# A change to a kernel

A Trainium2 kernel in raw Bass. Each change is traced through the code before it is run; then its result is given, and at the end why.

## The inputs

The reference program's inputs, by name, type and shape:

~~~text
L0_attn_x: float32 [4, 1024, 128]
L0_attn_slope_rate: float32 [8, 1, 1]
L0_attn_qkvu_w: float32 [512, 128]
L0_attn_qkvu_b: float32 [512]
L0_attn_out_w: float32 [128, 128]
L0_attn_out_b: float32 [128]
L0_attn_theta: float32 [8, 1, 16]
L0_ffn_wqkv: float32 [2, 128, 1536]
L0_ffn_q_scale: float32 [2, 64]
L0_ffn_k_scale: float32 [2, 64]
L0_ffn_wo: float32 [2, 512, 128]
L0_ffn_ln_g: float32 [2, 128]
L0_ffn_ln_b: float32 [2, 128]
L0_ffn_w1: float32 [2, 128, 682]
L0_ffn_b1: float32 [2, 682]
L0_ffn_w2: float32 [2, 341, 128]
L0_ffn_b2: float32 [2, 128]
L1_attn_wave_w: float32 [16, 128]
L1_attn_wave_b: float32 [16]
L1_attn_kernel_w: float32 [512, 128]
L1_attn_kernel_b: float32 [512]
L1_attn_out_w: float32 [128, 128]
L1_ffn_gate_w: float32 [128, 8]
L1_ffn_gate_b: float32 [8]
L1_ffn_w1: float32 [8, 128, 128]
L1_ffn_b1: float32 [8, 128]
L1_ffn_w2: float32 [8, 128, 128]
L1_ffn_b2: float32 [8, 128]
L1_ffn_w3: float32 [8, 128, 128]
L1_ffn_b3: float32 [8, 128]
~~~

## The kernel

This version passes the check below. Parts that the changes do not touch are left out, as marked.

~~~python
import math
from contextlib import ExitStack
import concourse.bass as bass
from concourse import mybir
F32 = mybir.dt.float32
BF16 = mybir.dt.bfloat16
I32 = mybir.dt.int32
U32 = mybir.dt.uint32
ALU = mybir.AluOpType
ACT = mybir.ActivationFunctionType
AXX = mybir.AxisListType.X
P = 128
B, N, D = 4, 1024, 128
T = N // P
BLK = 512
J = N // BLK
TB = BLK // P
LN_EPS = 1e-5
H, HD = 8, 16
G = 2
RMS_EPS = 1e-6
TWO_PI_HI, TWO_PI_MID, TWO_PI_LO = 6.28125, 0.0019350051879882812, 3.0199159819e-07
PI_IN = 3.1415925
ROUND = 12582912.0
LAYERS, HB, DH, WIN = 2, 8, 64, 64
INNER = HB * DH
PAIRS = HB // 2
HID = int(D * 4 * 2 / 3)
FB = -(-HID // P)
FW = [min(P, HID - P * i) for i in range(FB)]
HALF = P // 2
MASKED = -1e30
S, KS = 33, 64
CW = 2 * H + H * S
SC = 3
NCH = S // SC
CHUNKS = T * NCH
BCH = TB * NCH
GB = 5
LAG = 2
AHEAD_CHUNKS = 9
HALF_TABLE = 2 * NCH - 1
E_ = 8
EARLY = B - 1
def ap3(tensor_ap, dims):
    return bass.AP(tensor=tensor_ap.tensor, offset=tensor_ap.offset, ap=[tensor_ap.ap[0]] + [list(d) for d in dims])
def plan(steps):
    where, nxt, turns = {}, {}, {}
    for part_, b, what, *a in steps:
        for key, pool in KEYS[part_][what](*a):
            i = nxt.get(pool, 0)
            bank = pool[i % len(pool)]
            nxt[pool] = i + 1
            where[(b, *key)] = (bank, turns.get(bank, 0))
            turns[bank] = turns.get(bank, 0) + 1
    return where, turns
PROJ, SCORE, TURN, CB = ("pa", "pb"), ("sc",), ("ta", "tb"), ("c0", "c1")
PERIOD = 29.0
OPENING, LATE_OPENING, TAIL_AT = 7.0, 4.0, 22.0
SECOND_LAYER = 9.0
AT = {
# ... lines 62 to 65 left out
DENSE = (0.5, 0.59, 0.8)
HEAD_AT, GATHER_AT, GATHER_END = 20.8, 22.8, 44.0
NEXT_AT, NEXT_GATHER, NEXT_END = 17.3, 18.98, 20.78
SUM_LAG = 0.4
NORMS = (0, 1, 2, 3, 4, 6, 5, 7)
def norm_steps(m):
    return [("mean", m), ("var", m)]
def feed_forward_steps(l, j):
    return norm_steps(2 + 2 * l + j) + [("ff", l, j, f) for f in range(FB)] + [("down", l, j)]
def opening_steps():
    steps = [("zero",), ("xT",)] + [("kq", i) for i in range(2 * J * G)] + [("vu",), ("kt",), ("u",), ("KV",), ("E", 0), ("E", 1), ("heads", 0), ("E", 2), ("heads", 1)]
    steps += [("square", 0), ("E", 3), ("heads", 2), ("rms", 0), ("heads", 3), ("y", 0), ("square", 1), ("ao", 0), ("rms", 1), ("mean", 0), ("y", 1), ("var", 0), ("ao", 1)]
    return steps + [("mean", 1), ("shift", 0, 0), ("var", 1), ("shift", 0, 1)]
# ... lines 79 to 81 left out
    for i, step in enumerate(opening):
# ... lines 83 to 88 left out
        for what, phase in at.items():
# ... lines 90 to 106 left out
    for i, step in enumerate(steps[:HEAD]):
        out.append((NEXT_AT + (NEXT_GATHER - NEXT_AT) * i / HEAD, step))
    for i, step in enumerate(late):
# ... lines 110 to 119 left out
def schedule(e):
    out = []
    for b in range(B):
        out += [(PERIOD * b + time, ("first", b, *step)) for time, step in first_times(e)]
        out += [(PERIOD * b + time, ("second", b, *step)) for time, step in second_times() if b < B - 1 or time < TAIL_AT]
    return [step for _, step in sorted(out, key=lambda x: x[0])] + tail_steps()
def when(what, *a):
    if what == "w":
        return NCH * (a[0] - 1) + NCH // 2
    return BCH * (a[0] + 1) - 1 if what in ("cT", "co") else a[0]
def second_head(j):
    return [("x2t", j)] + [("wk", t) for t in range(TB * j, TB * (j + 1))] + [("pos", j)]
# ... lines 132 to 138 left out
        if n >= LAG:
            steps.append(("acc", n - LAG))
            if (n - LAG + 1) % BCH == 0:
                j = (n - LAG) // BCH
                steps += [("cT", j), ("co", j)]
        if n == HALF_TABLE - GB:
            steps += second_head(1)
    return steps
HEAD = 2 + TB + 1
CLEAR = 12
QE = E_ * EARLY * J
QL = QE + E_
QA = QL + E_
def expert_part(q):
    if q < QE:
        e, k = divmod(q, EARLY * J)
        return e, k // J, k % J
    return (q - QE) % E_, EARLY, (q - QE) // E_
def gating_steps(m):
    return [("x3T", m, j) for j in range(J)] + [("lg", m, j) for j in range(J)] + [("soft", m), ("rank", m), ("iT", m)]
def moe_steps(q0, q1, stages):
    out = []
    for q in range(q0, q1 + len(stages) - 1):
        for lag, what in enumerate(stages):
            if q0 <= q - lag < q1:
                out.append((what, q - lag))
    return out
def merge(main, side):
    out, done = [], 0
    for i, step in enumerate(main):
        out.append(step)
        while done < len(side) and (done + 1) * len(main) <= (i + 1) * len(side):
            out.append(side[done])
            done += 1
    return out + side[done:]
def tail_steps():
    late = second_head(1)
    done = {step for time, step in second_times() if time < TAIL_AT}
    second = [("second", B - 1, *x) for x in late + [x for x in second_steps() if x not in late] if x not in done]
    beside = [s for m in range(EARLY) for s in gating_steps(m)] + moe_steps(0, QE, ("h1", "h2", "y", "vs"))
    beside += [("x3T", EARLY, 0), ("lg", EARLY, 0)] + moe_steps(QE, QL, ("h1", "h2", "y"))
    last = moe_steps(QL, QA, ("h1", "h2", "y"))
    behind = [("x3T", EARLY, 1), ("lg", EARLY, 1)] + last[:3] + [("soft", EARLY), ("rank", EARLY)] + last[3:]
    behind += [("vs", q) for q in range(QE, QA)] + [("iT", EARLY)]
    h = len([x for x in late if x not in done])
    k = len(second) - CLEAR
    return second[:h] + merge(second[h:k], [("moe", B, *x) for x in beside]) + second[k:] + [("moe", B, *x) for x in behind]
FIRST_KEYS = {
    "xT": lambda: [(("xT", j), PROJ) for j in range(J)],
    "kq": lambda i: [(("kq", i), PROJ)],
    "zero": lambda: [],
    "vu": lambda: [(("vu", j), PROJ) for j in range(J)],
    "u": lambda: [(("u", j), PROJ) for j in range(J)],
# ... lines 192 to 214 left out
SECOND_KEYS = {
# ... lines 216 to 219 left out
    "co": lambda j: [(("co", j), ("c1",))],
}
MOE_BANKS = ("pa", "pb", "ta", "tb")
FINAL = ("c0", "c1", "pa", "pb", "ta", "tb", "c0", "c1")
MOE_KEYS = {
    "soft": lambda m: [(("pT", m), MOE_BANKS)],
    "rank": lambda m: [],
    "iT": lambda m: [(("iT", m, j), MOE_BANKS) for j in range(J)],
    **{k: (lambda k: lambda *i: [((k, *i), MOE_BANKS)])(k) for k in ("x3T", "lg", "h1", "h2", "y")},
    "vs": lambda q: [],
}
KEYS = {"first": FIRST_KEYS, "second": SECOND_KEYS, "moe": MOE_KEYS}
def build(nc, A):
    where, turns = plan(schedule("pe"))
    with ExitStack() as ctx:
        def sb(name, shape, dt=F32):
            return ctx.enter_context(nc.sbuf_tensor(name, shape, dt))
        psum = {n: ctx.enter_context(nc.psum_tensor(n, [P, BLK], F32)) for n in ("pa", "pb", "ta", "tb", "c0", "c1")}
        psum["sc"] = ctx.enter_context(nc.psum_tensor("sc", [P, 2, BLK], F32))
# ... lines 239 to 269 left out
        def col(i, rows=P):
            return cols[0:rows, i:i + 1]
# ... lines 272 to 279 left out
        keyT = sb("keyT", [P, 2, 2, PAIRS, HALF])
# ... lines 281 to 283 left out
        SIZE_A, SIZE_C = 11264, 9632
# ... lines 285 to 287 left out
        def part(which, *shape):
            n = 1
            for s in shape:
                n *= s
            at = used[which]
            used[which] = at + n
            v = (pool_c if which == "c" else pool_a)[:, at:at + n]
            if len(shape) == 1:
                return v
            names = " ".join(f"d{i}" for i in range(len(shape)))
            return v.rearrange(f"p ({names}) -> p {names}", **{f"d{i}": s for i, s in enumerate(shape)})
# ... lines 299 to 305 left out
        KV = part("a", T, D)
# ... lines 307 to 316 left out
        PT = part("b", 2, PAIRS, 2, P)
# ... lines 318 to 343 left out
        x3 = x2tok
# ... lines 345 to 347 left out
        prT, wt = (gates[:, k].rearrange("p m (t e) -> p m t e", t=T) for k in (2, 3))
        fin = pool_c[:, 0:B * N].rearrange("p (t d) -> p t d", d=D)
# ... lines 350 to 352 left out
        frs, fnb, ftmp = few[:, 8:10, :], few[:, 10, :], few[:, 11, :]
        x3T = pool_a[:, 5 * N:9 * N].rearrange("p (m n) -> p m n", m=B)
# ... lines 355 to 360 left out
        vm = vmix.rearrange("p a h d -> p (a h d)")
        def ys(q):
            if QE <= q < QL:
                return ys8[:, q - QE, :]
            return csy[:, (q - QL) % 4, :] if q >= QL + 4 else ys4[:, (q - QL if q >= QL else q) % 4, :]
        def indT(m, at, n):
            return (vm[0:E_] if m == EARLY else wq[0:E_, N * m:N * (m + 1)])[:, at:at + n]
        mw = rot.rearrange("p l t a w c -> p l (t a w c)").rearrange("p l (e i d) -> p (l e) i d", i=4, d=D)
        rk1 = lnc[:, 0, :].rearrange("p (t e f) -> p t e f", t=T, e=E_)
        rk2 = lnc[:, 1, :].rearrange("p (t e f) -> p t e f", t=T, e=E_)
        def lgS(m):
            return (x1, xb)[m % 2][0:E_, 1:1 + N]
        vacc = sb("vacc", [P, E_])
        v8 = sb("v8", [E_, D])
        assert max(used["a"], used["b"]) <= SIZE_A and used["c"] <= SIZE_C, used
        posr = pool_c[:, 0:N]
        ang = pool_c[:, N:3 * N].rearrange("p (g n) -> p g n", g=G)
        kk = pool_c[:, 3 * N:5 * N].rearrange("p (g n) -> p g n", g=G)
        rbase = pool_c[:, 5 * N:7 * N].rearrange("p (t c) -> p t c", t=T)
        qkscale = pool_c[:, 7 * N:7 * N + 512].rearrange("p (l c) -> p l c", l=LAYERS)
        tri = pool_c[:, 8 * N:8 * N + P]
        table = nc.dram_tensor("rows_of_x2", (N + 1, 2 * D), F32, kind="Internal").ap()
        x3_dram = nc.dram_tensor("x3_of_all", (B * N, D), F32, kind="Internal").ap()
        PER = {
            "x_loaded": 16, "a_rot": 8, "a_scan": 16, "a_state": 2, "a_zero": 1, "a_att": 1, "a_square": 2, "a_rstd": 2, "a_y": 3,
            "a_ln_square": 2, "a_ln_rstd": 2, "a_ln_out": 2, "ln_square": 6, "ln_rstd": 6, "ln_out": 6,
            "b_shift": 8, "b_square": 32, "b_ss": 32, "b_rn": 32, "b_cos": 16, "b_sin": 32, "b_qk": 16,
            "b_max": 16, "b_recip": 16, "b_mix0": 256, "b_mix1": 256, "b_newton": 48, "c_newton": 8, "f_shift": 9, "f_edge": 1, "f_hn": 4, "f_res": 2,
            "c_silu": 2, "c_act": 4, "c_pos": 26, "c_w": T, "c_table0": 48, "c_table1": 48, "c_prod": CHUNKS, "c_acc": CHUNKS - J,
            **{f"c_gather{i}": 16 * SC * -(-(CHUNKS - i) // GB) for i in range(GB)},
            "c_z": 2, "c_bn": 16, "c_rstd": 4, "c_x3": 8, "c_saved0": 16, "c_saved1": 16,
        }
        SEM = {n: ctx.enter_context(nc.semaphore(n)) for n in PER}
        MOE = {n: ctx.enter_context(nc.semaphore(f"d_{n}")) for n in ("x3", "max", "exp", "rank", "relu", "experts", "sum")}
        filled = {n: ctx.enter_context(nc.semaphore(f"{n}_filled")) for n in psum}
        drained = {n: ctx.enter_context(nc.semaphore(f"{n}_drained")) for n in psum}
        loaded0 = ctx.enter_context(nc.semaphore("first_weights_loaded"))
        loaded = ctx.enter_context(nc.semaphore("weights_loaded"))
        setup = {n: ctx.enter_context(nc.semaphore(f"setup_{n}")) for n in ("dve", "act", "pool", "ready")}
        last = {n: ctx.enter_context(nc.semaphore(f"final_{n}")) for n in ("filled", "vacc", "turned", "v8", "bn", "rstd", "newton", "out_a", "out_v", "stored")}
        def reach(eng, sem, value):
            if not isinstance(value, int) or value > 0:
                eng.wait_ge(sem, value)
                if not isinstance(value, int) and eng in (nc.gpsimd, nc.sync):
                    apart(eng)
        def apart(eng):
            eng.nop(nofuse=True)
        def norm(name, m):
            return ("a_" if m < 2 else "") + "ln_" + name, NORMS.index(m) - (0 if m < 2 else 2)
        def wait_norm(eng, name, m, b):
            sem, n = norm(name, m)
            wait(eng, sem, b, n + 1)
        def wait(eng, name, b, n):
            reach(eng, SEM[name], b * PER[name] + n)
        def wait_filled(eng, key, b):
            if b < 0:
                return
            bank, n = where[(b, *key)]
            reach(eng, filled[bank], n + 1)
            return psum[bank]
        def wait_drained(eng, key, b):
            if b >= 0:
                bank, n = where[(b, *key)]
                reach(eng, drained[bank], n + 1)
        def wait_free(eng, key, b):
            bank, n = where[(b, *key)]
            reach(eng, drained[bank], n)
            return psum[bank]
        def full(key, b):
            return filled[where[(b, *key)][0]]
        def empty(key, b):
            return drained[where[(b, *key)][0]]
        def moe_filled(eng, *key):
            return wait_filled(eng, key, B)
        def moe_drained(eng, *key):
            wait_drained(eng, key, B)
        def moe_free(eng, *key):
            return wait_free(eng, key, B)
        def moe_full(*key):
            return full(key, B)
        def moe_empty(*key):
            return empty(key, B)
        def run(eng, first, second, moe, order="pe"):
            for part_, b, *s in schedule(order):
                if part_ == "first":
                    first(b, *s)
                elif part_ == "second":
                    second(b, *s)
                else:
                    moe(*s)
        def chunk_added(eng, b, n):
            if n % BCH == BCH - 1:
                wait_filled(eng, ("sum", n // BCH), b)
            else:
                wait(eng, "c_acc", b, n + 1 - n // BCH)
        def attention_half(eng, b, j):
            if j:
                return wait_filled(eng, ("att",), b)[:, j, :]
            wait(eng, "a_att", b, 1)
            return psum["sc"][:, 0, :]
        def gel(l, j, f):
            return (lnc, lnq)[f % 2][:, (2 + 2 * l + j) % 2, :]
# ... lines 463 to 465 left out
        def at_start(b):
            return isinstance(b, int) and b == 0
        block = ctx.enter_context(nc.Block())
        @block.sync
        def _(sp):
            sp.wait_ge(setup["ready"], 1)
            def first(b, what, *a):
                if what == "xT" and not at_start(b):
                    wait(sp, "a_y", b - 1, 3)
                    sp.dma_start(xtok[:], A["batch"](A["x"], b)).then_inc(SEM["x_loaded"], 16)
                elif what == "v":
                    l, n = a
                    wait_drained(sp, ("vp", l, n), b)
                    i = T * l + n
                    for rows, at in ((slice(0, HALF), i % 3), (slice(HALF, P), (i + 1) % 3)):
                        sp.dma_start(vmix[rows, at], vring[rows, n % 2]).then_inc(SEM[f"b_mix{n % 2}"], 16)
            def second(b, what, *a):
                if what == "x2t":
                    j, = a
                    wait_drained(sp, ("x2t", j), b)
                    wait(sp, "c_prod", b, 0)
                    landed, half = SEM[f"c_table{j}"], x2tok[:, TB * j:TB * (j + 1), :]
                    rows = table[:, D:2 * D]
                    sp.dma_start(table[1 + BLK * j:1 + BLK * (j + 1), 0:D].rearrange("(t p) d -> p t d", p=P), half).then_inc(landed, 16)
                    sp.dma_start(rows[BLK * j:BLK * (j + 1)].rearrange("(t p) d -> p t d", p=P), half).then_inc(landed, 16)
                    if j == 0:
                        sp.dma_start(table[0:1, 0:D], x2tok[0:1, 0, :]).then_inc(landed, 16)
                    else:
                        sp.dma_start(rows[N:N + 1], x2tok[P - 1:P, T - 1, :]).then_inc(landed, 16)
                elif what == "co":
                    j, = a
                    wait(sp, "c_x3", b, TB * (j + 1))
                    sp.dma_start(A["batch"](A["flat"](x3_dram), b)[:, TB * j:TB * (j + 1), :], x3[:, TB * j:TB * (j + 1), :]).then_inc(SEM[f"c_saved{j}"], 16)
            def load_x3(m):
                for j in range(J):
                    sp.wait_ge(SEM[f"c_saved{j}"], 16 * (m + 1))
                if m:
                    moe_filled(sp, "x3T", m - 1, J - 1)
                else:
                    wait(sp, "a_y", B - 1, 3)
                sp.dma_start(xtok[:], A["batch"](x3_dram, m)).then_inc(MOE["x3"], 16)
            def moe(what, *a):
                if what == "x3T" and a == (0, 0):
                    load_x3(0)
                    wait(sp, "b_qk", B - 1, LAYERS * T)
                    for e in range(E_):
                        sp.dma_start(mw[:, e, 0:3, :], A["experts"][e]).then_inc(MOE["experts"], 16)
                        sp.dma_start(mw[:, e, 3, :], A["everywhere"](A["b3"], D * e, D)).then_inc(MOE["experts"], 16)
                elif what == "x3T" and a[1] == J - 1 and a[0] + 1 < EARLY:
                    load_x3(a[0] + 1)
            for dst, src in weight_loads[:n_first]:
                sp.dma_start(dst, src).then_inc(loaded0, 16)
            sp.dma_start(xtok[:], A["batch"](A["x"], 0)).then_inc(SEM["x_loaded"], 16)
            for dst, src in weight_loads[n_first:]:
                sp.dma_start(dst, src).then_inc(loaded, 16)
            run(sp, first, second, moe)
            for i in range(B * J):
                sp.wait_ge(last["out_v" if i % 2 else "out_a"], TB * (i // 2 + 1))
                sp.dma_start(A["outv"](i), fin[:, TB * i:TB * (i + 1), :]).then_inc(last["stored"], 16)
            for j in range(J):
                sp.wait_ge(SEM[f"c_saved{j}"], 16 * B)
            sp.wait_ge(last["stored"], 16 * B * J)
        @block.gpsimd
        def _(pool):
            pool.sem_inc(setup["ready"], 1)
            nc.gpsimd.memset(x1[:, 0:1], 0.0)
            nc.gpsimd.memset(xb[:, 0:1], 0.0)
            nc.gpsimd.memset(xm[:, 0:1], 0.0)
            nc.gpsimd.memset(keyT[:], 0.0)
            nc.gpsimd.memset(none[:], 0.0)
            nc.gpsimd.memset(vmix[:], 0.0)
            nc.gpsimd.memset(vacc[:], 0.0)
            nc.gpsimd.memset(meanw[:], 1.0 / D).then_inc(setup["pool"], 1)
            pool.wait_ge(setup["pool"], 1)
            def first(b, what, *a):
                if what == "zero":
                    wait_filled(pool, ("O", LAYERS - 1, T - 1), b - 1)
                    nc.gpsimd.memset(vp[:], 0.0).then_inc(SEM["a_zero"], 1)
            def gather(b, n):
                if n == 0:
                    wait(pool, "c_table0", b, 48)
                if n % BCH == 0:
                    wait(pool, "c_pos", b, 13 * (n // BCH + 1))
                if n == HALF_TABLE:
                    wait(pool, "c_table1", b, 48)
                if n >= GB:
                    chunk_added(pool, b, n - GB)
                else:
                    chunk_added(pool, b - 1, CHUNKS - 1 - (CHUNKS - 1 - n) % GB)
                t, c = divmod(n, NCH)
                for s in range(SC):
                    pool.indirect_dma_start(
                        gat[:, n % GB, s, :], None, table,
                        bass.IndirectOffsetOnAxis(ap=idx[:, t, SC * c + s:SC * c + s + 1], axis=0),
                    ).then_inc(SEM[f"c_gather{n % GB}"], 16)
            def second(b, what, *a):
                if what == "pos" and a[0] == 0:
                    for n in range(GB - 1):
                        gather(b, n)
                elif what == "w":
                    t, = a
                    wait(pool, "c_pos", b, 13 * (t // TB + 1))
                    wait(pool, "c_prod", b - (t < 2), NCH * (t - 1 + (T if t < 2 else 0)))
                    for c in range(2):
                        ins = nc.gpsimd.tensor_tensor(
                            wlh[:, t % 2, :, c, :], ap3(wk[:, t, 2 * H:], [[1, S], [S, H]]),
                            ap3(frac[:, S * t:, c], [[2, S], [0, H]]), ALU.mult)
                    ins.then_inc(SEM["c_w"], 1)
                elif what == "g":
                    n = a[0] + GB - 1
                    if n < CHUNKS:
                        gather(b, n)
            def moe(what, *a):
                pass
            run(pool, first, second, moe)
        @block.scalar
        def _(act):
            act.wait_ge(setup["ready"], 1)
            act.wait_ge(loaded0, 16 * n_first)
            def angles():
                act.wait_ge(setup["dve"], 8)
                for g in range(G):
                    nc.scalar.activation(csT[:, g, :], ang[:, g, :], ACT.Sin).then_inc(setup["act"], 1)
            def decays():
                act.wait_ge(loaded, 16 * n_loads)
                for h in range(H):
                    nc.scalar.activation(emask[:, h % 4, h // 4, :], tri, ACT.Exp, scale=slope[:, h:h + 1])
                nc.scalar.activation(es[:], slope_c[:], ACT.Exp).then_inc(setup["act"], 1)
            def log_exp():
                nc.scalar.preload_act_table_set("natural_log_exp_and_others")
            def copy_out(key, dst, b, view=None):
                src = wait_filled(act, key, b)
                nc.scalar.copy(dst, src[:, :] if view is None else view(src)).then_inc(empty(key, b), 1)
            def tiles(n):
                return lambda s: s[:, :].rearrange("p (a b) -> p a b", a=n)
# ... lines 601 to 723 left out
            def moe(what, *a):
# ... lines 725 to 728 left out
                elif what == "lg":
                    m, j = a
                    src = moe_filled(act, "lg", m, j)
                    if j == 0 and m >= 2:
                        moe_filled(act, "pT", m - 2)
                    nc.scalar.activation(lgS(m)[:, BLK * j:BLK * (j + 1)], src[0:E_, :], ACT.Identity, bias=gb[:]).then_inc(moe_empty("lg", m, j), 1)
                elif what == "soft":
                    m, = a
                    act.wait_ge(MOE["max"], 3 * m + 1)
                    nc.scalar.activation(lgS(m), lgS(m), ACT.Exp, bias=lgs[:, m, 0:1], accum_out=lgs[:, m, 1:2]).then_inc(MOE["exp"], 1)
                elif what == "iT":
                    m, = a
                    for j in range(J):
                        src = moe_filled(act, "iT", m, j)
                        nc.scalar.copy(indT(m, BLK * j, BLK), src[0:E_, :]).then_inc(moe_empty("iT", m, j), 1)
                elif what == "h1":
                    q, = a
                    src = moe_filled(act, "h1", q)
                    nc.scalar.activation(h1s[:, q % 2, :], src[:, :], ACT.Relu, bias=col(C1 + expert_part(q)[0])).then_inc(moe_empty("h1", q), 1)
                elif what == "h2":
                    q, = a
                    src = moe_filled(act, "h2", q)
                    nc.scalar.activation(h2s[:, q % 2, :], src[:, :], ACT.Relu, bias=col(C2 + expert_part(q)[0])).then_inc(moe_empty("h2", q), 1)
                elif what == "y":
                    q, = a
                    moe_drained(act, "y", q)
                    nc.scalar.activation(ys(q), ys(q), ACT.Relu).then_inc(MOE["relu"], 1)
            def token_rstd(sem, stats, logs, at):
                ts = slice(at, at + TB)
                stats()
                nc.scalar.activation(rst[:, 0, ts], mv[:, ts, 1], ACT.Ln, bias=col(EPS)).then_inc(sem, 1)
                logs()
                nc.scalar.activation(rst[:, 1, ts], rst[:, 0, ts], ACT.Exp, scale=-0.5).then_inc(sem, 1)
            run(act, first, second, moe, "act")
            for g in range(B):
                ts = slice(T * g, T * (g + 1))
                act.wait_ge(last["bn"], 2 * T * (g + 1))
                nc.scalar.activation(frs[:, 0, ts], fmv[:, ts, 1], ACT.Ln, bias=col(EPS)).then_inc(last["rstd"], 1)
                act.wait_ge(last["rstd"], 2 * g + 1)
                nc.scalar.activation(frs[:, 1, ts], frs[:, 0, ts], ACT.Exp, scale=-0.5).then_inc(last["rstd"], 1)
                act.wait_ge(last["newton"], 5 * (g + 1))
                for t in range(TB):
                    i = T * g + t
                    nc.scalar.activation(fin[:, i, :], psum[FINAL[2 * g]][:, P * t:P * (t + 1)], ACT.Identity, bias=fnb[:, i:i + 1],
                                         scale=frs[:, 1, i:i + 1]).then_inc(last["out_a"], 1)
        @block.vector
        def _(dve):
            V = nc.vector
            dve.wait_ge(setup["ready"], 1)
            dve.wait_ge(loaded0, 16 * n_first)
            for g in range(G):
                V.tensor_scalar(ang[:, g, :], posr, col(TH + g), None, ALU.mult)
            V.tensor_copy(identb[:], ident[:]).then_inc(setup["dve"], 1)
# ... lines 782 to 790 left out
            dve.wait_ge(setup["dve"], 7)
            V.tensor_scalar(ang[:, :, :], ang[:, :, :], -PI_IN, None, ALU.max).then_inc(setup["dve"], 1)
            def shift(dst, src, j, sem):
                V.tensor_copy(dst[0:64], src[0:64, 1 + BLK * j:1 + BLK * (j + 1)]).then_inc(SEM[sem], 1)
                V.tensor_copy(dst[64:P], src[64:P, BLK * j:BLK * (j + 1)]).then_inc(SEM[sem], 1)
            def block_of(x, j):
                return x[:, 1 + BLK * j:1 + BLK * (j + 1)]
            def polish(r, x, t, sem, done):
                V.scalar_tensor_tensor(t, x, -0.5, r, ALU.mult, ALU.mult).then_inc(sem, 1)
                done(1)
                V.tensor_tensor(t, t, r, ALU.mult).then_inc(sem, 1)
                done(2)
                V.scalar_tensor_tensor(r, t, 1.5, r, ALU.add, ALU.mult).then_inc(sem, 1)
                done(3)
# ... lines 805 to 966 left out
            def normalize(b, l, t):
                i = T * l + t
                wait(dve, "b_rn", b, 2 * i + 2)
                polish(ssq[:, t % 2, 1, :], ssq[:, t % 2, 0, :], newt[:, 0:16], SEM["b_newton"], lambda k: wait(dve, "b_newton", b, 3 * i + k))
                for w, key in enumerate((("qp", l, t), ("kp", l, t))):
                    src = wait_filled(dve, key, b)
                    V.tensor_tensor(qn[:, w], src[:, :].rearrange("p (h d) -> p h d", h=HB),
                                    ap3(ssq[:, t % 2, 1, HB * w:HB * (w + 1)], [[1, HB], [0, DH]]), ALU.mult).then_inc(empty(key, b), 1)
# ... lines 975 to 988 left out
            def token_polish(at, sem, done):
                ts = slice(at, at + TB)
                V.tensor_scalar(rst[:, 0, ts], mv[:, ts, 1], LN_EPS, None, ALU.add).then_inc(sem, 1)
                done(1)
                polish(rst[:, 1, ts], rst[:, 0, ts], newt[:, 0:TB], sem, lambda k: done(1 + k))
            def second(b, what, *a):
# ... lines 995 to 1010 left out
                elif what == "co":
# ... lines 1012 to 1024 left out
                    for t in range(TB * j, TB * (j + 1)):
                        V.tensor_scalar(x3[:, t, :], zc[:, t % TB, :], mv[:, t, 0:1], rst[:, 1, t:t + 1], ALU.subtract, ALU.mult).then_inc(SEM["c_x3"], 1)
            def moe(what, *a):
                if what == "soft":
                    m, = a
                    moe_drained(dve, "lg", m, J - 1)
                    V.tensor_reduce(lgs[:, m, 0:1], lgS(m), AXX, ALU.max, negate=True).then_inc(MOE["max"], 1)
                    dve.wait_ge(MOE["exp"], m + 1)
                    V.reciprocal(lgs[:, m, 2:3], lgs[:, m, 1:2]).then_inc(MOE["max"], 1)
                    dve.wait_ge(MOE["max"], 3 * m + 2)
                    V.tensor_scalar(lgS(m), lgS(m), lgs[:, m, 2:3], None, ALU.mult).then_inc(MOE["max"], 1)
                    src = moe_filled(dve, "pT", m)
                    V.tensor_copy(prT[:, m], src[:, 0:T * E_].rearrange("p (t e) -> p t e", t=T)).then_inc(moe_empty("pT", m), 1)
                elif what == "rank":
                    ranks(*a)
                elif what == "y":
                    q, = a
                    src = moe_filled(dve, "y", q)
                    V.tensor_tensor(ys(q).rearrange("p (t c) -> p t c", t=TB), src[:, :].rearrange("p (t c) -> p t c", t=TB),
                                    ap3(mw[:, expert_part(q)[0], 3, :], [[0, TB], [1, D]]), ALU.add).then_inc(moe_empty("y", q), 1)
            def positions(b, j):
                ts = slice(TB * j, TB * (j + 1))
                p4, l4, f4 = pos[:, ts], lo[:, ts], frac.rearrange("p (t s) c -> p t s c", t=T)[:, ts]
                wait(dve, "c_act", b, 2 * (j + 1))
                wait(dve, "c_w", b - 1, TB * (j + 1))
                def step(i, ins):
                    ins.then_inc(SEM["c_pos"], 1)
                    wait(dve, "c_pos", b, 13 * j + i)
                def spread(k):
                    return ap3(fp[:, k, ts], [[1, TB], [0, S]])
                step(1, V.tensor_reduce(fp[:, 0, ts], sgt[:, 0, ts], AXX, ALU.add))
                step(2, V.tensor_reduce(fp[:, 1, ts], sgt[:, 1, ts], AXX, ALU.add))
                step(3, V.tensor_scalar(fp[:, 2, ts], fp[:, 0, ts], 15.0 / H, 1.0, ALU.mult, ALU.add))
                step(4, V.scalar_tensor_tensor(fp[:, 3, ts], fp[:, 1, ts], 16.0 / H, base[:, ts], ALU.mult, ALU.add))
                step(5, V.tensor_tensor(p4, ap3(sidx[:], [[0, TB], [1, S]]), spread(2), ALU.mult))
                step(6, V.tensor_tensor(p4, p4, spread(3), ALU.add))
                step(7, V.tensor_scalar(p4, p4, 0.0, N - 1.0, ALU.max, ALU.min))
                step(8, V.tensor_scalar(l4, p4, ROUND, ROUND, ALU.add, ALU.subtract))
                step(9, V.tensor_tensor(f4[:, :, :, 0], l4, p4, ALU.is_gt))
                step(10, V.tensor_tensor(l4, l4, f4[:, :, :, 0], ALU.subtract))
                step(11, V.tensor_tensor(f4[:, :, :, 1], p4, l4, ALU.subtract))
                step(12, V.tensor_scalar(f4[:, :, :, 0], f4[:, :, :, 1], -1.0, 1.0, ALU.mult, ALU.add))
                wait(dve, f"c_gather{(BCH * (j + 1) - 1) % GB}", b - 1, 16 * SC * ((BCH * (j + 1) - 1) // GB + 1))
                V.tensor_scalar(idx[:, ts], l4, 1.0, None, ALU.add).then_inc(SEM["c_pos"], 1)
            def ranks(m):
                other = ap3(prT[:, m], [[E_, T], [0, E_], [1, E_]])
                own = ap3(prT[:, m], [[E_, T], [1, E_], [0, E_]])
                moe_drained(dve, "pT", m)
                def step(i, ins):
                    ins.then_inc(MOE["rank"], 1)
                    dve.wait_ge(MOE["rank"], 7 * m + i)
                step(1, V.tensor_tensor(rk1, other, own, ALU.is_gt))
                step(2, V.tensor_tensor(rk2, other, own, ALU.is_equal))
                step(3, V.tensor_tensor(rk2, rk2, ap3(ties[:], [[0, T], [E_, E_], [1, E_]]), ALU.mult))
                step(4, V.tensor_tensor(rk1, rk1, rk2, ALU.add))
                step(5, V.tensor_reduce(cnt[:, m], rk1.rearrange("p t e f -> p (t e) f"), AXX, ALU.add))
                step(6, V.tensor_scalar(ind[:, m], cnt[:, m], 1.5, None, ALU.is_lt))
                V.tensor_tensor(wt[:, m], ind[:, m].rearrange("p (t e) -> p t e", t=T), prT[:, m], ALU.mult).then_inc(MOE["rank"], 1)
            run(dve, first, second, moe, "dve")
            dve.wait_ge(MOE["sum"], 1)
            V.tensor_copy(vacc[:], psum["sc"][:, 0, 0:E_]).then_inc(last["vacc"], 1)
            dve.wait_ge(last["turned"], 1)
            V.tensor_copy(v8[:], psum["sc"][0:E_, 1, 0:D]).then_inc(last["v8"], 1)
            def final_bank(i):
                return psum[FINAL[i // TB]][:, P * (i % TB):P * (i % TB + 1)]
            def final_stats(g):
                dve.wait_ge(last["filled"], g + 1)
                for i in range(T * g, T * (g + 1)):
                    V.bn_stats(fbn[:, i, :], final_bank(i)).then_inc(last["bn"], 1)
                dve.wait_ge(last["bn"], 2 * T * g + T)
                for i in range(T * g, T * (g + 1)):
                    V.bn_aggr(fmv[:, i, :], fbn[:, i, :]).then_inc(last["bn"], 1)
            def final_norm(g):
                ts = slice(T * g, T * (g + 1))
                dve.wait_ge(last["rstd"], 2 * g + 2)
                V.tensor_scalar(frs[:, 0, ts], fmv[:, ts, 1], LN_EPS, None, ALU.add).then_inc(last["newton"], 1)
                dve.wait_ge(last["newton"], 5 * g + 1)
                polish(frs[:, 1, ts], frs[:, 0, ts], ftmp[:, ts], last["newton"], lambda k: dve.wait_ge(last["newton"], 5 * g + 1 + k))
                V.scalar_tensor_tensor(fnb[:, ts], fmv[:, ts, 0], -1.0, frs[:, 1, ts], ALU.mult, ALU.mult).then_inc(last["newton"], 1)
                for i in range(T * g + TB, T * (g + 1)):
                    V.tensor_scalar(fin[:, i, :], final_bank(i), fmv[:, i, 0:1], frs[:, 1, i:i + 1], ALU.subtract, ALU.mult).then_inc(last["out_v"], 1)
            for g in range(B):
                final_stats(g)
                if g:
                    final_norm(g - 1)
            final_norm(B - 1)
        @block.tensor
        def _(pe):
            pe.wait_ge(setup["ready"], 1)
# ... lines 1114 to 1116 left out
            PE = nc.tensor
            mm = PE.matmul
            def turn_tiles(out, src, n=TB):
                for i in range(n):
                    ins = PE.transpose(out[:, P * i:P * (i + 1)], src(i), ident[:])
                return ins
            def first(b, what, *a):
# ... lines 1124 to 1128 left out
                elif what == "kq":
# ... lines 1130 to 1134 left out
                    out = wait_free(pe, ("kq", i), b)
                    mm(out[:, :], wkq[:, w, P * g:P * (g + 1)], xin[:, BLK * j:BLK * (j + 1)], start=True, stop=True).then_inc(full(("kq", i), b), 1)
                elif what == "vu":
                    if at_start(b):
# ... lines 1139 to 1294 left out
            def block_of(x, j):
                return x[:, 1 + BLK * j:1 + BLK * (j + 1)]
# ... lines 1297 to 1341 left out
            def moe(what, *a):
# ... lines 1343 to 1349 left out
                    turn_tiles(out, lambda i: (xtok if m < EARLY else x3)[:, TB * j + i, :]).then_inc(moe_full("x3T", m, j), 1)
                elif what == "lg":
# ... lines 1352 to 1354 left out
                    out = moe_free(pe, "lg", m, j)
                    mm(out[0:E_, :], gw[:], x3T[:, m, BLK * j:BLK * (j + 1)], start=True, stop=True).then_inc(moe_full("lg", m, j), 1)
                elif what == "soft":
                    m, = a
                    pe.wait_ge(MOE["max"], 3 * m + 3)
                    out = moe_free(pe, "pT", m)
                    apart(pe)
# ... lines 1362 to 1364 left out
                elif what == "iT":
                    m, = a
                    pe.wait_ge(MOE["rank"], 7 * (m + 1))
                    for j in range(J):
                        out = moe_free(pe, "iT", m, j)
                        for i in range(TB):
                            t = TB * j + i
                            ins = PE.transpose(out[0:E_, P * i:P * (i + 1)], ind[:, m, E_ * t:E_ * (t + 1)], ident[:])
                        ins.then_inc(moe_full("iT", m, j), 1)
                elif what in ("h1", "h2", "y", "vs"):
                    expert(what, *a)
            def expert(what, q):
                e, m, j = expert_part(q)
                if what == "h1":
                    if q == 0:
                        pe.wait_ge(MOE["experts"], 32 * E_)
                elif what == "h2":
                    moe_drained(pe, "h1", q)
# ... lines 1383 to 1385 left out
                    apart(pe)
                else:
                    if q == 0:
                        pe.wait_ge(drained["sc"], turns["sc"])
                    pe.wait_ge(MOE["rank"], 7 * (m + 1))
                    pe.wait_ge(MOE["relu"], q + 1)
                if what == "vs":
                    for i in range(TB):
                        ins = mm(psum["sc"][:, 0, e:e + 1], ys(q)[:, P * i:P * (i + 1)], wt[:, m, TB * j + i, e:e + 1],
                                 start=(q == 0 and i == 0), stop=(q == QA - 1 and i == TB - 1), skip_group_check=True)
                    if q == QA - 1:
                        ins.then_inc(MOE["sum"], 1)
                    return
                out = moe_free(pe, what, q)
                if what == "h1":
                    ins = mm(out[:, :], mw[:, e, 0, :], x3T[:, m, BLK * j:BLK * (j + 1)], start=True, stop=True)
                elif what == "h2":
                    ins = mm(out[:, :], mw[:, e, 1, :], h1s[:, q % 2, :], start=True, stop=True)
                else:
                    for i in range(TB):
                        ins = mm(out[:, P * i:P * (i + 1)], h2s[:, q % 2, P * i:P * (i + 1)], mw[:, e, 2, :], start=True, stop=True)
                ins.then_inc(moe_full(what, q), 1)
            run(pe, first, second, moe)
            def final_tiles(g):
                return [(psum[FINAL[2 * g + j]][:, P * i:P * (i + 1)], BLK * j + P * i) for j in range(J) for i in range(TB)]
            def final_rows(g):
                for out, at in final_tiles(g):
                    PE.matmul(out, x3T[:, g, at:at + P], ident[:], start=(at % BLK == 0), stop=False, is_transpose=True, skip_group_check=True)
            def final_sums(g):
                for out, at in final_tiles(g):
                    ins = mm(out, indT(g, at, P), v8[:], start=False, stop=(at % BLK == BLK - P), skip_group_check=True)
                ins.then_inc(last["filled"], 1)
            for c in CB:
                pe.wait_ge(drained[c], turns[c])
            for bank in MOE_BANKS:
                pe.wait_ge(drained[bank], turns[bank])
            final_rows(0)
            pe.wait_ge(last["vacc"], 1)
            PE.transpose(psum["sc"][0:E_, 1, 0:D], vacc[:], ident[:]).then_inc(last["turned"], 1)
            final_rows(1)
            final_rows(2)
            pe.wait_ge(last["v8"], 1)
            for g in range(B):
                if g == B - 1:
                    pe.wait_ge(last["out_a"], TB)
                    pe.wait_ge(last["out_v"], TB)
                    final_rows(g)
                final_sums(g)
def kernel(**inputs):
    import numpy as np
    import concourse.bacc as _bacc
    from concourse.bass_utils import run_bass_kernel_spmd as _run
    f = lambda n: np.ascontiguousarray(np.asarray(inputs[n]))
    c = np.ascontiguousarray
    rows = np.array([(4 * g + r) * HD + d for g in range(G) for r in range(4) for _ in range(2) for d in range(HD)])
# ... lines 1441 to 1450 left out
    def pad(a, n, axis):
        width = [(0, 0)] * a.ndim
        width[axis] = (0, n - a.shape[axis])
        return np.pad(a, width)
# ... lines 1455 to 1468 left out
    phase = np.tile(np.repeat(np.array([np.pi / 2, 0.0], np.float32), HD), 4).reshape(P, 1)
    ones = np.ones((P, 1), np.float32)
# ... lines 1471 to 1487 left out
    sc = bs[None, :] ** power[:, None]
    sc = np.concatenate([sc, sc], -1)
# ... lines 1490 to 1508 left out
    for name, a in host.items():
        arrays[f"in_{name}"] = a
        dram[name] = nc.dram_tensor(f"in_{name}", a.shape, mybir.dt.from_np(a.dtype), kind="ExternalInput").ap()
    out = nc.dram_tensor("out", (B, N, D), F32, kind="ExternalOutput").ap()
    def everywhere(row, n):
        return bass.AP(tensor=row.tensor, offset=row.offset, ap=[[0, P], [1, n]])
# ... lines 1515 to 1528 left out
    def batch_of(t, b):
        rows_ = t[b * N:(b + 1) * N] if isinstance(b, int) else t[bass.ds(b * N, N)]
        return rows_.rearrange("(t p) d -> p t d", p=P)
    A = {"x": dram["x"].rearrange("b n d -> (b n) d"), "loads": loads, "batch": batch_of, "flat": lambda t: t,
# ... lines 1533 to 1539 left out
~~~

## The check

Each version is built for the chip and then run in the instruction-level simulator with its race detector on. The run must end, and the outputs must be finite and agree with the reference within bounds. A version can fail by a data race, a semaphore race, a deadlock, NaN or inf, wrong values, a read of memory that it has not written, or a refusal by the build. The simulator fills memory that was never written with NaN and refuses most reads of bytes that still belong to an earlier tile.

## Change 1, to the kernel above

~~~diff
--- before.py
+++ after.py
@@ -145,6 +145,7 @@
             steps += second_head(1)
     return steps
 HEAD = 2 + TB + 1
+OUT_A = (T, T, T, TB)
 CLEAR = 12
 QE = E_ * EARLY * J
 QL = QE + E_
@@ -178,8 +179,16 @@
     beside = [s for m in range(EARLY) for s in gating_steps(m)] + moe_steps(0, QE, ("h1", "h2", "y", "vs"))
     beside += [("x3T", EARLY, 0), ("lg", EARLY, 0)] + moe_steps(QE, QL, ("h1", "h2", "y"))
     last = moe_steps(QL, QA, ("h1", "h2", "y"))
-    behind = [("x3T", EARLY, 1), ("lg", EARLY, 1)] + last[:3] + [("soft", EARLY), ("rank", EARLY)] + last[3:]
-    behind += [("vs", q) for q in range(QE, QA)] + [("iT", EARLY)]
+    behind = [("x3T", EARLY, 1), ("lg", EARLY, 1)] + last[:3] + [("soft", EARLY), ("rank", EARLY)]
+    for i, step in enumerate(last[3:]):
+        behind.append(step)
+        if i % 2 and i < 2 * TB:
+            behind.append(("wa", i // 2))
+        if step[0] == "y" and step[1] >= QL + 2:
+            behind.append(("ws", step[1] - 2))
+        if i == 2 * TB:
+            behind.append(("iT", EARLY))
+    behind += [("ws", QA - 2), ("ws", QA - 1)]
     h = len([x for x in late if x not in done])
     k = len(second) - CLEAR
     return second[:h] + merge(second[h:k], [("moe", B, *x) for x in beside]) + second[k:] + [("moe", B, *x) for x in behind]
@@ -226,7 +235,7 @@
     "rank": lambda m: [],
     "iT": lambda m: [(("iT", m, j), MOE_BANKS) for j in range(J)],
     **{k: (lambda k: lambda *i: [((k, *i), MOE_BANKS)])(k) for k in ("x3T", "lg", "h1", "h2", "y")},
-    "vs": lambda q: [],
+    "vs": lambda q: [], "ws": lambda q: [], "wa": lambda i: [],
 }
 KEYS = {"first": FIRST_KEYS, "second": SECOND_KEYS, "moe": MOE_KEYS}
 def build(nc, A):
@@ -371,6 +380,8 @@
         def lgS(m):
             return (x1, xb)[m % 2][0:E_, 1:1 + N]
         vacc = sb("vacc", [P, E_])
+        ones = sb("ones", [P, 1])
+        wsum = keyT.rearrange("p a b c d -> p (a b c d)").rearrange("p (e d) -> p e d", e=E_)
         v8 = sb("v8", [E_, D])
         assert max(used["a"], used["b"]) <= SIZE_A and used["c"] <= SIZE_C, used
         posr = pool_c[:, 0:N]
@@ -391,7 +402,7 @@
             "c_z": 2, "c_bn": 16, "c_rstd": 4, "c_x3": 8, "c_saved0": 16, "c_saved1": 16,
         }
         SEM = {n: ctx.enter_context(nc.semaphore(n)) for n in PER}
-        MOE = {n: ctx.enter_context(nc.semaphore(f"d_{n}")) for n in ("x3", "max", "exp", "rank", "relu", "experts", "sum")}
+        MOE = {n: ctx.enter_context(nc.semaphore(f"d_{n}")) for n in ("x3", "max", "exp", "rank", "relu", "experts", "weighted", "sum")}
         filled = {n: ctx.enter_context(nc.semaphore(f"{n}_filled")) for n in psum}
         drained = {n: ctx.enter_context(nc.semaphore(f"{n}_drained")) for n in psum}
         loaded0 = ctx.enter_context(nc.semaphore("first_weights_loaded"))
@@ -520,7 +531,10 @@
                 sp.dma_start(dst, src).then_inc(loaded, 16)
             run(sp, first, second, moe)
             for i in range(B * J):
-                sp.wait_ge(last["out_v" if i % 2 else "out_a"], TB * (i // 2 + 1))
+                g, j = divmod(i, J)
+                sp.wait_ge(last["out_a"], sum(OUT_A[:g]) + (OUT_A[g] if j else TB))
+                if j:
+                    sp.wait_ge(last["out_v"], T * (g + 1) - sum(OUT_A[:g + 1]))
                 sp.dma_start(A["outv"](i), fin[:, TB * i:TB * (i + 1), :]).then_inc(last["stored"], 16)
             for j in range(J):
                 sp.wait_ge(SEM[f"c_saved{j}"], 16 * B)
@@ -535,6 +549,7 @@
             nc.gpsimd.memset(none[:], 0.0)
             nc.gpsimd.memset(vmix[:], 0.0)
             nc.gpsimd.memset(vacc[:], 0.0)
+            nc.gpsimd.memset(ones[:], 1.0)
             nc.gpsimd.memset(meanw[:], 1.0 / D).then_inc(setup["pool"], 1)
             pool.wait_ge(setup["pool"], 1)
             def first(b, what, *a):
@@ -767,9 +782,9 @@
                 act.wait_ge(last["rstd"], 2 * g + 1)
                 nc.scalar.activation(frs[:, 1, ts], frs[:, 0, ts], ACT.Exp, scale=-0.5).then_inc(last["rstd"], 1)
                 act.wait_ge(last["newton"], 5 * (g + 1))
-                for t in range(TB):
+                for t in range(OUT_A[g]):
                     i = T * g + t
-                    nc.scalar.activation(fin[:, i, :], psum[FINAL[2 * g]][:, P * t:P * (t + 1)], ACT.Identity, bias=fnb[:, i:i + 1],
+                    nc.scalar.activation(fin[:, i, :], psum[FINAL[i // TB]][:, P * (t % TB):P * (t % TB + 1)], ACT.Identity, bias=fnb[:, i:i + 1],
                                          scale=frs[:, 1, i:i + 1]).then_inc(last["out_a"], 1)
         @block.vector
         def _(dve):
@@ -1037,11 +1052,32 @@
                     V.tensor_copy(prT[:, m], src[:, 0:T * E_].rearrange("p (t e) -> p t e", t=T)).then_inc(moe_empty("pT", m), 1)
                 elif what == "rank":
                     ranks(*a)
+                elif what == "wa":
+                    i, = a
+                    dve.wait_ge(MOE["rank"], 7 * B)
+                    dve.wait_ge(MOE["relu"], QL)
+                    for e in range(E_):
+                        weigh(E_ * i + e, QE + e, i, E_ * (i - 1) + e)
+                elif what == "ws":
+                    q, = a
+                    dve.wait_ge(MOE["relu"], q + 1)
+                    for i in range(TB):
+                        n = E_ * TB + TB * (q - QL) + i
+                        weigh(n, q, i, n - 1 if i else E_ * (TB - 1) + q - QL)
                 elif what == "y":
                     q, = a
                     src = moe_filled(dve, "y", q)
                     V.tensor_tensor(ys(q).rearrange("p (t c) -> p t c", t=TB), src[:, :].rearrange("p (t c) -> p t c", t=TB),
                                     ap3(mw[:, expert_part(q)[0], 3, :], [[0, TB], [1, D]]), ALU.add).then_inc(moe_empty("y", q), 1)
+            def weigh(n, q, i, last_of):
+                e, m, j = expert_part(q)
+                y, w = ys(q)[:, P * i:P * (i + 1)], wt[:, m, TB * j + i, e:e + 1]
+                if last_of < 0:
+                    ins = V.tensor_scalar(wsum[:, e, :], y, w, None, ALU.mult)
+                else:
+                    dve.wait_ge(MOE["weighted"], last_of + 1)
+                    ins = V.scalar_tensor_tensor(wsum[:, e, :], y, w, wsum[:, e, :], ALU.mult, ALU.add)
+                ins.then_inc(MOE["weighted"], 1)
             def positions(b, j):
                 ts = slice(TB * j, TB * (j + 1))
                 p4, l4, f4 = pos[:, ts], lo[:, ts], frac.rearrange("p (t s) c -> p t s c", t=T)[:, ts]
@@ -1101,7 +1137,7 @@
                 dve.wait_ge(last["newton"], 5 * g + 1)
                 polish(frs[:, 1, ts], frs[:, 0, ts], ftmp[:, ts], last["newton"], lambda k: dve.wait_ge(last["newton"], 5 * g + 1 + k))
                 V.scalar_tensor_tensor(fnb[:, ts], fmv[:, ts, 0], -1.0, frs[:, 1, ts], ALU.mult, ALU.mult).then_inc(last["newton"], 1)
-                for i in range(T * g + TB, T * (g + 1)):
+                for i in range(T * g + OUT_A[g], T * (g + 1)):
                     V.tensor_scalar(fin[:, i, :], final_bank(i), fmv[:, i, 0:1], frs[:, 1, i:i + 1], ALU.subtract, ALU.mult).then_inc(last["out_v"], 1)
             for g in range(B):
                 final_stats(g)
@@ -1392,9 +1428,7 @@
                 if what == "vs":
                     for i in range(TB):
                         ins = mm(psum["sc"][:, 0, e:e + 1], ys(q)[:, P * i:P * (i + 1)], wt[:, m, TB * j + i, e:e + 1],
-                                 start=(q == 0 and i == 0), stop=(q == QA - 1 and i == TB - 1), skip_group_check=True)
-                    if q == QA - 1:
-                        ins.then_inc(MOE["sum"], 1)
+                                 start=(q == 0 and i == 0), stop=False, skip_group_check=True)
                     return
                 out = moe_free(pe, what, q)
                 if what == "h1":
@@ -1419,16 +1453,18 @@
                 pe.wait_ge(drained[c], turns[c])
             for bank in MOE_BANKS:
                 pe.wait_ge(drained[bank], turns[bank])
-            final_rows(0)
+            for g in range(B - 1):
+                final_rows(g)
+            for e in range(E_):
+                pe.wait_ge(MOE["weighted"], E_ * TB + TB * (e + 1))
+                ins = mm(psum["sc"][:, 0, e:e + 1], wsum[:, e, :], ones[:], start=False, stop=(e == E_ - 1), skip_group_check=True)
+            ins.then_inc(MOE["sum"], 1)
             pe.wait_ge(last["vacc"], 1)
             PE.transpose(psum["sc"][0:E_, 1, 0:D], vacc[:], ident[:]).then_inc(last["turned"], 1)
-            final_rows(1)
-            final_rows(2)
             pe.wait_ge(last["v8"], 1)
             for g in range(B):
                 if g == B - 1:
-                    pe.wait_ge(last["out_a"], TB)
-                    pe.wait_ge(last["out_v"], TB)
+                    pe.wait_ge(last["out_a"], OUT_A[0])
                     final_rows(g)
                 final_sums(g)
 def kernel(**inputs):
~~~

### Trace

**1. Hunks**
- `OUT_A = (8, 8, 8, 4)`: the number of output tiles ScalarE writes per batch.
- `tail_steps`: drops `vs` for q = 48..63, adds `wa` 0..3 and `ws` q, moves `("iT", 3)` earlier.
- `MOE_KEYS`: `ws` and `wa` take no banks.
- New `ones` [128,1]. `wsum` is a [128,8,128] view of `keyT` (2·2·4·64 = 1024 elements).
- New semaphore `MOE["weighted"]`.
- SP: output waits on `out_a` and `out_v` are recomputed.
- Pool: memset of `ones`.
- ACT: the final loop runs `OUT_A[g]` tiles from `FINAL[i // TB]`.
- DVE: `wa`, `ws` and `weigh` write `wsum`; `final_norm` starts at `OUT_A[g]`.
- PE: `vs` loses its `sum` increment; `final_rows(1..2)` move up; eight matmuls `wsum × ones` go into `sc[:,0,e]`; the g = 3 waits change.

**2. New step order.** QE = 48, QL = 56, QA = 64. `last` is h1 56; h1 57, h2 56; h1 58, h2 57, y 56; … ; h2 63, y 62; y 63, 24 steps in all. `last[3:]` by index:
- i0 h1 58, i1 h2 57 (+wa0), i2 y56, i3 h1 59 (+wa1), i4 h2 58, i5 y57 (+wa2)
- i6 h1 60, i7 h2 59 (+wa3), i8 y58 (+ws56, iT), i11 y59 (+ws57), i14 y60 (+ws58)
- i17 y61 (+ws59), i18 h2 63, i19 y62 (+ws60), i20 y63 (+ws61), then ws62 and ws63

All wa steps precede all ws steps, and each ws from 56 to 63 appears once.

**3. Do other engines accept the new names?** PE's `moe` sends only `("h1","h2","y","vs")` to `expert`. The ACT, SP and Pool chains end without an else in the printed lines, so `wa` and `ws` emit nothing there.

**4. `weighted` counts.**
- wa i, e is increment 8i+e+1. For i = 0, `last_of` = e−8 < 0, so it overwrites `wsum[:, e]`. For i ≥ 1 it waits 8(i−1)+e+1, the previous write of the same e.
- ws56: n = 32..35. For i = 0 it waits 24+0+1 = 25, which is wa3 for e = 0. For i = 1 it waits 33.
- ws63: n = 60..63, first wait 32.
- `expert_part(56)` = (0,3,1), so e = q−QL as assumed.
- PE waits 32+4(e+1) = 36..64, the last write of each e.

DVE is the only incrementer and its queue is FIFO, so each value has one meaning.

**5. Reads of `ys` and `wt`.** wa waits `rank` ≥ 28 (the `wt[:,3]` write) and `relu` ≥ 56. ws waits `relu` ≥ q+1. ACT's relu q needs only DVE's y q, which is issued earlier than ws q, so there is no cycle.

**6. Reuse of `ys` slots.** q = 56..59 use `ys4` slots 0..3, q = 60..63 use `csy` 0..3, and 48..55 use `ys8`. No slot is reused within 48..63. DVE's y56 overwrites the `ys4` slot read by PE's vs44; it waits on `filled` of y56, a later matmul. The Trainium skill's TensorE page states that matmuls end in program order, which closes this.

**7. `wsum` over `keyT`.** Pool memsets `keyT` at setup, so the bytes are written under that name. Could a late reader of `keyT` collide with wa0? The users of `keyT` are in left-out lines. wa0 sits behind `rank` ≥ 28, which follows `pT` 3, filled by PE after all first and second steps in its program order. PE reads are therefore finished. `keyT` has the default dtype F32, matching `ones`.

**8. `ones`.** The memset stands before the `meanw` memset that carries `setup["pool"]`, and Pool waits on it. Both cover all 128 partitions, so each core handles its own partitions in order. PE's opening waits (lines 1114 to 1116) are left out. The printed chain runs Pool `a_zero` or `c_w` → DVE `c_w` wait → `weighted` → PE, long before the read.

**9. `("iT", 3)` moved.** PE waits `rank` ≥ 28, which was issued earlier on DVE. `indT(3)` is `vm`, used only in the first part as printed. Banks come from `plan`, which follows the new order. The final waits `drained[bank] ≥ turns[bank]` still cover it.

**10. Accumulation in `sc` bank 0.** vs0 has `start=True` and clears the bank's bits. vs q ≤ 47 covers all e for m = 0..2, setting bits on columns 0..7. The new matmuls use `start=False` and add. `final_rows` use `start=True` only on c0..tb, which are other banks. out[d] = Σ_p wsum[p,e,d], with wsum[p,e,d] = Σ over tiles of y·w, the same sum the removed vs steps formed. Shapes are lhsT [128,128], rhs [128,1]. `sum` is on the last matmul.

**11. `final_rows(1..2)` moved up.** They need `x3T` for m ≤ 2 and drained banks. The `drained` waits just above cover c0, c1, pa, pb, ta, tb. The PE chain is weighted → sum → DVE vacc → turned → v8, and it has no cycle.

**12. ACT final tiles.**
- g = 0: i = 0..7, banks c0 (t 0..3) and c1 (t 4..7, column t%4).
- g = 3: i = 24..27, `FINAL[6]` = c0, while DVE takes i = 28..31 from c1.
- ACT waits `newton` ≥ 5(g+1), which follows that group's `bn_stats` through `rstd` and `bn`.

Do ACT and DVE meet in a bank? While ACT reads c0/c1 for g = 0, DVE does stats on pa/pb or ta/tb. DVE's `final_stats(3)` reads c0/c1 after `filled` ≥ 4. That follows PE's `out_a` ≥ 8, which marks all ACT reads of c0 and c1 for g = 0. ACT's g = 1 and g = 2 reads are of pa/pb and ta/tb, whose stats are finished by `bn`.

**13. Removed wait `out_v ≥ TB` on PE.** DVE no longer reads c1 in `final_norm(0)`. Its `bn_stats` reads are ordered through bn → ACT → `out_a` ≥ 8, so the rewrite of c0/c1 is guarded.

**14. `fmv`, `frs`, `fnb` reads.** Previously the DVE loop read `frs[:,1]` after polish's `done(3)`, and that is unchanged for g = 3. ACT reads `fnb[:, 0..7]`, all written by the instruction giving `newton` 5. DVE's `frs[:,0,ts]` write waits `rstd` 2g+2 as before. Groups use disjoint `ts`.

**15. SP waits.**
- `out_a`: i = 0..7 wait 4, 8, 12, 16, 20, 24, 28, 28. ACT's total is 28.
- `out_v` for odd i: 8−8 = 0, 16−16 = 0, 24−24 = 0, 32−28 = 4. DVE's total is 4.

The three waits `wait_ge(out_v, 0)` are called directly, not through `reach`, which skips zero values. A wait of ≥ 0 is met at once and guards nothing, since those tiles are covered by `out_a`. Whether the builder or the detector objects to a zero wait, the Trainium skill does not say. The `drained[c] ≥ turns[c]` waits are all positive, so they give no comparison.

**16. Operand legality.** `scalar_tensor_tensor` has SBUF inputs `y` and `wsum` and a pointer scalar `w`, all starting at partition 0, all F32 as far as printed, and in place on `wsum`. SBUF grows by 4 bytes per partition plus padding. One semaphore is added to roughly 80, against the 256 on the core, of which some are reserved.

**17. Forecast.** No certain fault follows from the printed lines. The riskiest new access is `wsum` over `keyT`, closed by `dve.wait_ge(MOE["rank"], 7 * B)`. Next is PE rewriting c0/c1, closed by `pe.wait_ge(last["out_a"], OUT_A[0])`. The zero waits on `out_v` and the unseen `keyT` users remain as residual risk. A pass is expected.

Verdict before the run: it passes the check (chance of passing: 77 in 100).

### Result

The version passed the check. It also gave the right result on a Trainium2 chip.

## Why change 1 passed

A near version failed with a data race:

~~~text
PsumBankConflict: PSUM bank conflict (core 0): Activation READ(c1) and the earlier DVE READ(c1) both use PSUM bank 5, partitions 0-31, and nothing orders them: the earlier instruction is DVE instruction #2185 and engine Activation is only synchronized with DVE instructions through #2183.
[cut]
~~~

From that version to this one:

~~~diff
--- before.py
+++ after.py
@@ -146,5 +146,5 @@
     return steps
 HEAD = 2 + TB + 1
-OUT_A = 6
+OUT_A = (T, T, T, TB)
 CLEAR = 12
 QE = E_ * EARLY * J
@@ -533,7 +533,7 @@
             for i in range(B * J):
                 g, j = divmod(i, J)
-                sp.wait_ge(last["out_a"], OUT_A * g + (OUT_A if j else TB))
+                sp.wait_ge(last["out_a"], sum(OUT_A[:g]) + (OUT_A[g] if j else TB))
                 if j:
-                    sp.wait_ge(last["out_v"], (T - OUT_A) * (g + 1))
+                    sp.wait_ge(last["out_v"], T * (g + 1) - sum(OUT_A[:g + 1]))
                 sp.dma_start(A["outv"](i), fin[:, TB * i:TB * (i + 1), :]).then_inc(last["stored"], 16)
             for j in range(J):
@@ -783,5 +783,5 @@
                 nc.scalar.activation(frs[:, 1, ts], frs[:, 0, ts], ACT.Exp, scale=-0.5).then_inc(last["rstd"], 1)
                 act.wait_ge(last["newton"], 5 * (g + 1))
-                for t in range(OUT_A):
+                for t in range(OUT_A[g]):
                     i = T * g + t
                     nc.scalar.activation(fin[:, i, :], psum[FINAL[i // TB]][:, P * (t % TB):P * (t % TB + 1)], ACT.Identity, bias=fnb[:, i:i + 1],
@@ -1138,5 +1138,5 @@
                 polish(frs[:, 1, ts], frs[:, 0, ts], ftmp[:, ts], last["newton"], lambda k: dve.wait_ge(last["newton"], 5 * g + 1 + k))
                 V.scalar_tensor_tensor(fnb[:, ts], fmv[:, ts, 0], -1.0, frs[:, 1, ts], ALU.mult, ALU.mult).then_inc(last["newton"], 1)
-                for i in range(T * g + OUT_A, T * (g + 1)):
+                for i in range(T * g + OUT_A[g], T * (g + 1)):
                     V.tensor_scalar(fin[:, i, :], final_bank(i), fmv[:, i, 0:1], frs[:, 1, i:i + 1], ALU.subtract, ALU.mult).then_inc(last["out_v"], 1)
             for g in range(B):
@@ -1465,6 +1465,5 @@
             for g in range(B):
                 if g == B - 1:
-                    pe.wait_ge(last["out_a"], OUT_A)
-                    pe.wait_ge(last["out_v"], T - OUT_A)
+                    pe.wait_ge(last["out_a"], OUT_A[0])
                     final_rows(g)
                 final_sums(g)
~~~

The easiest place to break is the split of the final tiles between ScalarE and VectorE. The Trainium skill's PSUM page states that two engines on one bank and quadrant collide, read against read included, even on disjoint columns; the message applies the same rule. Both engines index `FINAL[i // TB]`, so a bank holds four tiles. After `act.wait_ge(last["newton"], 5 * (g + 1))`, no wait separates ScalarE's tile loop from the VectorE loop that ends `final_norm`.

`OUT_A = (T, T, T, TB)` keeps the split on a bank edge. For g = 0..2 ScalarE takes all eight tiles and `range(T * g + OUT_A[g], T * (g + 1))` is empty. For g = 3 ScalarE reads tiles 24..27 from c0 and VectorE reads 28..31 from c1. The original kernel was protected the same way, with ScalarE on `FINAL[2 * g]` and VectorE on the other bank.

With `OUT_A = 6`, ScalarE reads tiles 4 and 5 from c1 while VectorE reads tiles 6 and 7 from c1. In the message, #2183 is likely the `fnb` write that brings `newton` to 5, and #2185 likely the tile 7 read two instructions later. The near version on a chip: not run.

The trace in hindsight. The forecast was right. Step 12 decided it by placing ScalarE on c0 and VectorE on c1 for g = 3, but step 17 did not rank that split among the risks.

- Step 12, "DVE does stats on pa/pb or ta/tb": only ta/tb, since `final_stats(1)` is issued before `final_norm(0)`, which gives `newton` 5.
- Step 16, "roughly 80": 88 semaphores are printed before the change, 89 after.

Steps 7, 8, 9 and 11 rested partly on left-out lines (users of `keyT` and `vmix`, PE's opening waits, the writer of `x3T`). The pass settles two doubts: the zero-valued `out_v` waits are accepted, and no race was reported on `wsum` over `keyT`.

To carry over. When a change moves PSUM evacuation work between ScalarE and VectorE, map each tile index to its bank and check that the split falls on a bank edge, or that a wait separates the two engines. Two reads of different columns of one bank and quadrant still collide.
